# A change to a kernel

A Trainium2 kernel in raw Bass. Each change is traced through the code before it is run; then its result is given, and at the end why.

## The inputs

From the reference program:

~~~python
kernel_name = 'mk_vit_tower_cls_d4_tok_img768_r4_6d49c2'
~~~

The reference program's inputs, by name, type and shape:

~~~text
x: float32 [32, 3, 64, 64]
cls_tok: float32 [1, 1, 192]
L0_tok_W: float32 [192, 768]
L0_tok_b: float32 [192]
L0_attn_wq: float32 [192, 192]
L0_attn_bq: float32 [192]
L0_attn_wk: float32 [192, 192]
L0_attn_bk: float32 [192]
L0_attn_wv: float32 [192, 192]
L0_attn_bv: float32 [192]
L0_attn_wo: float32 [192, 192]
L0_attn_bo: float32 [192]
L0_ffn_gate_w: float32 [192, 16]
L0_ffn_gate_b: float32 [16]
L0_ffn_bias: float32 [16]
L0_ffn_Wu: float32 [16, 192, 128]
L0_ffn_bu: float32 [16, 128]
L0_ffn_Wg: float32 [16, 192, 128]
L0_ffn_bg: float32 [16, 128]
L0_ffn_Wd: float32 [16, 128, 192]
L0_ffn_bd: float32 [16, 192]
L0_ffn_sWu: float32 [192, 128]
L0_ffn_sbu: float32 [128]
L0_ffn_sWg: float32 [192, 128]
L0_ffn_sbg: float32 [128]
L0_ffn_sWd: float32 [128, 192]
L0_ffn_sbd: float32 [192]
L1_attn_w: float32 [1, 576]
L1_ffn_gate_weight: float32 [8, 192]
L1_ffn_gate_bias: float32 [8]
L1_ffn_w1: float32 [8, 128, 192]
L1_ffn_w2: float32 [8, 192, 128]
L1_ffn_w3: float32 [8, 128, 192]
L1_ffn_sw1: float32 [128, 192]
L1_ffn_sw2: float32 [192, 128]
L1_ffn_sw3: float32 [128, 192]
L2_attn_w_qkv: float32 [576, 192]
L2_attn_b_qkv: float32 [576]
L2_attn_w_proj: float32 [192, 192]
L2_attn_b_proj: float32 [192]
L2_ffn_norm_scale: float32 [192]
L2_ffn_gate_w: float32 [16, 192]
L2_ffn_gate_b: float32 [16]
L2_ffn_mlp1_w: float32 [16, 768, 192]
L2_ffn_mlp1_b: float32 [16, 768]
L2_ffn_mlp2_w: float32 [16, 192, 384]
L2_ffn_mlp2_b: float32 [16, 192]
L3_attn_dw_w: float32 [192, 1, 9]
L3_attn_pw_w: float32 [12, 16, 16]
L3_attn_pw_b: float32 [192]
L3_attn_ak_w: float32 [12, 9, 16]
L3_attn_ak_b: float32 [108]
L3_attn_pt_w: float32 [192, 192]
L3_attn_pt_b: float32 [192]
L3_ffn_W1: float32 [8, 768, 192]
L3_ffn_b1: float32 [8, 768]
L3_ffn_W2: float32 [8, 192, 768]
L3_ffn_b2: float32 [8, 192]
L3_ffn_Wr1: float32 [192, 192]
L3_ffn_br1: float32 [192]
L3_ffn_Wr2: float32 [8, 192]
L3_ffn_br2: float32 [8]
~~~

## The kernel

This version passes the check below. Parts that the changes do not touch are left out, as marked.

~~~python
from contextlib import ExitStack
import numpy as np
import concourse.bass as bass
from concourse import mybir
F32 = mybir.dt.float32
F32R = mybir.dt.float32r
BF16 = mybir.dt.bfloat16
I32 = mybir.dt.int32
ALU = mybir.AluOpType
ACT = mybir.ActivationFunctionType
AX = mybir.AxisListType.X
IMAGES, PATCHES = 32, 16
SEQ = PATCHES + 1
TOKENS = IMAGES * SEQ
D = 192
KC = 96
CH = D // KC
PER_TILE = 7
TR = PER_TILE * SEQ
TILES = -(-IMAGES // PER_TILE)
TPAD = TILES * TR
LAST = TOKENS - (TILES - 1) * TR
HALF = TOKENS // 2
FIRST = -(-HALF // TR)
HEADS, HD = 12, 16
HPC = HEADS // CH
TAPS = 9
# ... lines 28 to 36 left out
MOE = [
    dict(kind="silu", n=17, pairs=1, routed=16, top=4, groups=8, top_groups=4, shared=1, bias=True),
    dict(kind="silu", n=9, pairs=1, routed=8, top=2, groups=4, top_groups=2, shared=1, bias=False),
    dict(kind="swiglu", n=16, pairs=3, routed=16, top=4, groups=0, top_groups=0, shared=0, bias=True),
    dict(kind="relu", n=8, pairs=3, routed=8, top=2, groups=0, top_groups=0, shared=0, bias=True),
]
for _m in MOE:
    _m["units"] = 2 * _m["pairs"]
    _m["blocks"] = _m["pairs"] * (2 if _m["kind"] == "relu" else 1)
    _m["tail"] = _m["n"] % 2 == 0
    _m["loops"] = (_m["n"] - 1) // 2
MAXP, MAXB = 3, 6
# ... lines 49 to 61 stand in the diff
    with ExitStack() as ctx:
        def sb(name, shape, dt=F32):
            return ctx.enter_context(nc.sbuf_tensor(name, shape, dt))
        def sem(name):
            return ctx.enter_context(nc.semaphore(name))
        V = {}
        packs = {}
        for p, items in PACKS.items():
            packs[p] = sb(p, [128, sum(c for _, _, c in items)])
            at = 0
            for name, rows, cols in items:
                V[name] = packs[p][:, at:at + cols]
                at += cols
        def v3(name, a):
            return V[name].rearrange("p (a b) -> p a b", a=a)
        maskA = sb("maskA", [128, TR], BF16)
        maskB = sb("maskB", [128, 4 * TR], BF16)
        h = sb("h", [128, TILES, D])
        xhat = sb("xhat", [128, TILES, D])
        xrms = sb("xrms", [128, TILES, D])
        xT = sb("xT", [128, CH, TPAD])
        st = sb("st", [128, TILES, 6])
        mv = sb("mv", [128, TILES, 2])
        nt = sb("nt", [128, 4, 2 * TILES])
        nti = sb("nti", [128, 2 * TILES], I32)
        rope = sb("rope", [128, 2, 2 * D])
        qk = sb("qk", [128, 2, 2 * D])
        qkT = sb("qkT", [128, 2, 2 * CH, TR])
        hidden_or_scores = sb("hidden_or_scores", [128, 2 * MAXB * TOKENS])
        patches = hidden_or_scores[:, 0:IN_CH * (D + TPAD)].rearrange("p (c r) -> p c r", c=IN_CH)
# ... lines 92 to 94 left out
        probT = sb("probT", [128, 2, HEADS, TR])
# ... lines 96 to 102 left out
        uT = sb("uT", [128, CH, TPAD])
# ... lines 104 to 109 left out
        ca = sb("ca", [128, CH, TPAD])
        moved = sb("moved", [128, TAPS, TILES, HEADS])
        rtap = sb("rtap", [128, TILES, HEADS])
        kexp = sb("kexp", [128, TILES, TAPS * HEADS])
        kmx = sb("kmx", [128, TILES, HEADS])
        vtok = sb("vtok", [128, TILES, D])
        conv = sb("conv", [128, D])
        W1 = sb("W1", [128, 2, CH, MAXP * 256])
# ... lines 118 to 124 stand in the diff
        gsig = sb("gsig", [128, 2, HALF])
        lin = sb("lin", [128, 2, HALF])
        cw = sb("cw", [128, TILES, GMAX])
        lg = sb("lg", [128, TILES, 16])
# ... lines 129 to 132 left out
        gpick = sb("gpick", [128, TILES, 8])
        chosen = sb("chosen", [128, TILES, 24])
        largest = sb("largest", [128, TILES, 8])
        s5 = sb("s5", [128, 2, TILES])
        biases = sb("biases", [128, 2, 2 * MAXP])
        lin_bias = sb("lin_bias", [128, 2, MAXP])
        rT = sb("rT", [128, CH, TPAD])
        cwT = sb("cwT", [128, TPAD])
        spare = sb("spare", [128, 1])
        ps = ctx.enter_context(nc.psum_tensor("ps", [128, 8, 512], F32))
        packed = {p: sem("loaded_" + p) for p in PACKS}
        patches_in = [sem(f"patches_in{c}") for c in range(IN_CH)]
        masks_in = sem("masks_in")
        vec = sem("vec_step")
        filled = sem("filled")
        tok_psum = sem("tok_psum")
        ln_ready = sem("ln_ready")
        xT_psum = sem("xT_psum")
# ... lines 151 to 201 left out
        w1_loaded = [sem("w1_loaded0"), sem("w1_loaded1")]
        w1_high = sem("w1_high")
        w1_low = sem("w1_low")
        x_high = sem("x_high")
        x_low = sem("x_low")
# ... lines 207 to 219 left out
        for L, m in enumerate(MOE):
# ... lines 221 to 230 left out
        def weigh(eng, t, part):
            k0, k1 = ((0, TAPS_A), (TAPS_A, TAPS))[part]
            shape = [TR, k1 - k0, HEADS, HD]
            eng.tensor_tensor(prod[0:TR, t % 2, k0:k1, :].rearrange("p k (h d) -> p k h d", d=HD),
                              vtok[0:TR, t, :].rearrange("p (h d) -> p h d", d=HD).unsqueeze(1).broadcast_to(shape),
                              moved[0:TR, k0:k1, t, :].unsqueeze(3).broadcast_to(shape),
                              ALU.mult).then_inc(prod_ready[part], 1)
# ... lines 238 to 247 left out
        def _(sp):
            for c in range(IN_CH):
                sp.dma_start(patches[:, c, :], A["patches"][:, c, :]).then_inc(patches_in[c], 16)
            sp.dma_start(packs["p_tok"][:, :], A["p_tok"][:, :]).then_inc(packed["p_tok"], 16)
            sp.dma_start(packs["p_l0"][:, :], A["p_l0"][:, :]).then_inc(packed["p_l0"], 16)
            def load_first(L, e, b):
                m = MOE[L]
                P = m["pairs"]
                if isinstance(e, int) and e < 2:
# ... lines 257 to 263 stand in the diff
                if m["bias"]:
                    for used in (a_used, b_used):
                        if early:
                            need(sp, used, m["u0"])
                        else:
                            sp.wait_ge(used, (e - 1) * m["units"] + m["u0"])
                    sp.dma_start(biases[:, b, 0:2 * m["pairs"]], A[f"bias_{L}"][e, :, :]).then_inc(biases_loaded[b], 16)
                if early:
                    need(sp, y_psum, m["y0"])
                else:
                    sp.wait_ge(y_psum, (e - 1) * 3 + m["y0"])
                sp.dma_start(W2[:, b, 0:m["blocks"], :], A[f"W2_{L}"][e, :, :, :]).then_inc(w2_loaded[b], 16)
            for L, m in enumerate(MOE):
# ... lines 277 to 280 left out
                if L < 3:
                    p = f"p_l{L + 1}"
                    sp.dma_start(packs[p][:, :], A[p][:, :]).then_inc(packed[p], 16)
# ... lines 284 to 300 left out
            for t in range(TILES):
                sp.wait_ge(h_done, t + 1)
                sp.dma_start(out[t * TR:t * TR + rows(t), :], h[0:rows(t), t, :]).then_inc(stored, 16)
            sp.wait_ge(stored, 16 * TILES)
        @block.tensor
        def _(pe):
            def bank(i, r=TR, c0=0, c1=512):
                return ps[0:r, i, c0:c1]
# ... lines 309 to 318 left out
            def xhat_of(n):
                return xrms if n == 5 else xhat
            def transpose_x(n, t0, t1):
                for t in range(t0, t1):
                    pe.wait_ge(ln_ready, TILES * n + t + 1)
                    before = [p for p in range(t) if x_bank(n, p) == x_bank(n, t)]
                    if before:
# ... lines 326 to 331 stand in the diff
                last.then_inc(xT_psum, 1)
            def attention(a, n):
                wqkv, wo = v3(f"wqkv{a}", CH), v3(f"wo{a}", CH)
# ... lines 335 to 359 left out
                def scores(t):
# ... lines 361 to 364 left out
                    for g in range(3):
                        need(pe, exp_ready, 3 * (g0 + t - 1) + g + 1)
                        for c in range(CH):
                            a0, a1 = max(4 * g, HPC * c), min(4 * g + 4, HPC * c + HPC)
# ... lines 369 to 406 left out
                def transpose_result(t):
                    pe.wait_ge(ln_ready, TILES * (n + 1) + t + 1)
# ... lines 409 to 433 left out
            def trilinear(n):
                def scores(t):
# ... lines 436 to 442 left out
                    for c in range(CH):
                        last = pe.matmul(o, xT[0:KC, c, t * TR:(t + 1) * TR], v3("w2v", CH)[0:KC, c, :],
                                         start=False, stop=(c == 1))
                    last.then_inc(tri_psum, 1)
                def transpose_p(t):
                    pe.wait_ge(tri_exp, t + 1)
                    need(pe, triT_ready, t - 1)
                    pe.transpose(ps[0:TR, (5, 2)[t % 2], 0:TR], prob[0:TR, t % 2, 0, :],
                                 V["ident"][0:TR, 0:TR]).then_inc(triT_psum, 1)
                def outputs(t):
                    pe.wait_ge(triT_ready, t + 1)
                    need(pe, h_added, TILES + t - 1)
                    pe.matmul(bank(t % 2, TR, 0, D), probT[0:TR, t % 2, 0, :], xhat[0:TR, t, :],
                              start=True, stop=True).then_inc(trio_psum, 1)
                transpose_x(n, 0, 2)
                pe.wait_ge(packed["p_l1"], 16)
                scores(0)
                scores(1)
                transpose_x(n, 2, TILES)
# ... lines 462 to 469 left out
            def convolution(n):
                pe.wait_ge(packed["p_l3"], 16)
                ptw = v3("ptw", CH)
# ... lines 473 to 475 left out
                for f in range(2):
                    a0, a1 = image_half(f)
# ... lines 478 to 483 left out
                for f in range(2):
                    a0, a1 = image_half(f)
# ... lines 486 to 517 left out
                for t in range(TILES):
                    need(pe, conv_used, t - 1)
                    for k in range(TAPS):
# ... lines 521 to 524 left out
                        last = pe.matmul(bank(2 + t % 2, TR, 0, D), sh[0:TR, k, :], prod[0:TR, t % 2, k, :],
                                         start=(k == 0), stop=(k == TAPS - 1))
                    last.then_inc(shift_psum, 1)
            def mixture(L, n):
                m = MOE[L]
                P, U, Bk, E = m["pairs"], m["units"], m["blocks"], m["routed"]
# ... lines 531 to 537 stand in the diff
                        for q in range(CH):
                            for f in range(2):
# ... lines 540 to 553 stand in the diff
                def hidden(e, b):
                    pe.wait_ge(w1_low, e * P + (m["q0"] + P))
                    for u in range(U):
                        j, f = u // 2, u % 2
                        first = isinstance(e, int) and e == 0
                        if first and u < 2:
                            pe.wait_ge(x_low, TILES * L + (FIRST, TILES)[f])
                        if not (isinstance(e, int) and m["u0"] + e * U + u < 2):
                            pe.wait_ge(a_used, e * U + (m["u0"] + u - 1))
# ... lines 563 to 573 stand in the diff
                                transpose_x(n, FIRST, TILES)
                            gate_logits()
                def down(e, b, loads):
                    pe.wait_ge(w2_loaded[b], loads * 16)
# ... lines 578 to 605 left out
                if m["bias"]:
# ... lines 607 to 613 left out
                    pe.transpose(bank(7, G, 0, TR), cw[0:TR, 4, 0:G], V["ident"][0:TR, 0:TR]).then_inc(cwT_psum, 1)
# ... lines 615 to 636 left out
            pe.wait_ge(conv_used, TILES)
            mixture(3, 7)
        @block.scalar
        def _(sc_):
# ... lines 641 to 657 stand in the diff
                                 scale=V["w3v"][0:KC, c:c + 1], bias=V["w1v"][0:KC, c:c + 1])
                    if n == 6:
                        for c in range(CH):
                            act_(xpad[0:KC, c, t * PER_TILE:(t + 1) * PER_TILE, PAD:PAD + SEQ],
                                 src[:, c, :].rearrange("p (i s) -> p i s", i=PER_TILE), ACT.Copy).then_inc(pad_ready, 1)
                    last = act_(xT[0:KC, :, a0:a0 + TR], src, ACT.Copy)
# ... lines 664 to 669 left out
            def attention(a, n):
                g0 = TILES * a
                def take_qk(t):
                    sc_.wait_ge(qkT_psum, g0 + t + 1)
                    need(sc_, s_psum, 3 * (g0 + t - 1))
                    act_(qkT[0:KC, t % 2, :, :], ps[0:KC, 2, 0:2 * CH * TR].rearrange("p (c r) -> p c r", c=2 * CH),
                         ACT.Copy).then_inc(qkT_ready, 1)
# ... lines 677 to 694 left out
                def take_p(t):
                    need(sc_, o_psum, g0 + t - 1)
                    sc_.wait_ge(pT_psum, 3 * (g0 + t) + 1)
                    act_(probT[0:TR, t % 2, 0:4, :], ps[0:TR, 6, 0:4 * TR].rearrange("p (c r) -> p c r", c=4),
                         ACT.Copy).then_inc(pT0_ready, 1)
# ... lines 700 to 720 left out
            def trilinear():
                for s in range(TILES + 1):
# ... lines 723 to 727 left out
                    if s >= 1:
# ... lines 729 to 731 left out
                        act_(probT[0:TR, t % 2, 0, :], ps[0:TR, (5, 2)[t % 2], 0:TR], ACT.Copy).then_inc(triT_ready, 1)
            def convolution():
                for t in range(TILES):
                    sc_.wait_ge(vt_psum, t + 1)
                    act_(vtok[0:TR, t, :], ps[0:TR, 6 + t % 2, 0:D], ACT.Copy).then_inc(vt_ready, 1)
                sc_.wait_ge(kern_sub, 1)
                act_(kexp[0:TR, :, :], kexp[0:TR, :, :], ACT.Exp).then_inc(kern_exp, 1)
                for b, (k0, k1) in enumerate(((0, TAPS_A), (TAPS_A, TAPS))):
                    sc_.wait_ge(moved_psum, b + 1)
                    n = (k1 - k0) * TILES * HEADS
                    act_(moved[0:TR, k0:k1, :, :].rearrange("p k t h -> p (k t h)"), ps[0:TR, b, 0:n],
                         ACT.Copy).then_inc(moved_ready, 1)
            def split(L, e, b, j, loads):
                m = MOE[L]
                cols = slice(j * 256, (j + 1) * 256)
                sc_.wait_ge(w1_loaded[b], loads * 16)
                if isinstance(e, int) and e < 2:
# ... lines 749 to 755 stand in the diff
                        split(L, e, 1 - e, j, MOE[L][f"w{1 - e}"] + 1)
            def mixture(L):
                m = MOE[L]
                P, U, E = m["pairs"], m["units"], m["routed"]
                if L == 3:
                    for q in range(CH):
                        for f in range(2):
                            w = TPAD // 2 + f
                            a0 = f * (TPAD // 2)
                            sc_.wait_ge(r_psum, 2 * q + f + 1)
                            act_(rT[0:KC, q, a0:a0 + w], ps[0:KC, 2 + 2 * q + f, 0:w], ACT.Relu,
                                 bias=V["br1"][0:KC, q:q + 1]).then_inc(r_ready, 1)
# ... lines 768 to 770 left out
                def units(e, b, loads, ahead=True):
                    if m["bias"] and m["kind"] != "swiglu":
                        sc_.wait_ge(biases_loaded[b], (loads + m[f"b{b}"]) * 16)
                    for u in range(U):
                        j, f = u // 2, u % 2
                        U0 = m["u0"] + u
                        if m["kind"] == "silu":
# ... lines 778 to 781 left out
                            act_(gate[:, f, :], ps[:, 2 * f, 0:HALF], ACT.Silu, bias=bias).then_inc(a_used, 1)
# ... lines 783 to 786 left out
                        else:
# ... lines 788 to 790 left out
                            act_(gsig[:, f, :], gate[:, f, :], ACT.Sigmoid, scale=1.702).then_inc(sig_ready, 1)
# ... lines 792 to 802 left out
                if m["bias"]:
# ... lines 804 to 806 left out
                    act_(cwT[0:G, 0:4 * TR], ps[0:G, 7, 0:4 * TR], ACT.Copy).then_inc(cwT_ready, 1)
                    sc_.wait_ge(cwT_psum, 2 * at + 2)
                    act_(cwT[0:G, 4 * TR:5 * TR], ps[0:G, 7, 0:TR], ACT.Copy).then_inc(cwT_ready, 1)
# ... lines 810 to 812 left out
            sc_.wait_ge(packed["p_l1"], 16)
# ... lines 814 to 831 left out
        def _(pool):
            pool.memset(vpad_all[:, :], 0.0).then_inc(filled, 1)
            pool.memset(xpad[:, :, :, :], 0.0).then_inc(filled, 1)
            def attention(a):
                g0 = TILES * a
                def mask_keys(t):
                    pool.wait_ge(qkT_ready, g0 + t + 1)
                    pool.tensor_tensor(kmask[0:KC, t % 2, HPC:, :],
                                       qkT[0:KC, t % 2, CH + 1, :].unsqueeze(1).broadcast_to([KC, HPC, TR]),
                                       V["hmask"][0:KC, :].unsqueeze(2).broadcast_to([KC, HPC, TR]),
                                       ALU.mult).then_inc(kmask_ready[1], 1)
                def normalise(t):
                    pool.wait_ge(rowsum_ready, g0 + t + 1)
                    p = prob[0:TR, t % 2, :, :]
                    pool.tensor_tensor(p, p, rowsum[0:TR, t % 2, :].unsqueeze(2).broadcast_to([TR, HEADS, TR]),
                                       ALU.mult).then_inc(prob_ready, 1)
# ... lines 848 to 857 left out
                    need(pool, shift_psum, t - 1)
                    weigh(pool, t, 1)
            def split(L, e, b, j):
# ... lines 861 to 868 stand in the diff
                        split(L, e, 1 - e, j)
            def mixture(L):
                m = MOE[L]
                P, U = m["pairs"], m["units"]
                def units(e, b, ahead=True):
                    for u in range(U):
                        j, f = u // 2, u % 2
                        if m["kind"] == "swiglu":
                            pool.wait_ge(sig_ready, e * U + (u + 1))
                            pool.tensor_tensor(gsig[:, f, :], gate[:, f, :], gsig[:, f, :],
                                               ALU.mult).then_inc(glu_ready, 1)
# ... lines 880 to 891 left out
            pool.tensor_copy(maskA[:, :], V["same_q"]).then_inc(masks_in, 1)
            pool.tensor_copy(maskB[:, :], V["same_k"]).then_inc(masks_in, 1)
# ... lines 894 to 902 left out
            pool.tensor_tensor(fold[0:KC, :, :], v3("pww", CH)[0:KC, 1, :].unsqueeze(1).broadcast_to([KC, TAPS, KC]),
                               v3("dww", CH)[0:KC, 1, :].unsqueeze(2).broadcast_to([KC, TAPS, KC]),
                               ALU.mult).then_inc(folded, 1)
# ... lines 906 to 909 left out
        def _(dve):
            steps = [0]
            def link(ins):
                steps[0] += 1
                ins.then_inc(vec, 1)
                dve.wait_ge(vec, steps[0])
            tt, ts, stt = dve.tensor_tensor, dve.tensor_scalar, dve.scalar_tensor_tensor
# ... lines 917 to 927 left out
            def statistics(t0, t1):
                for t in range(t0, t1):
                    last = dve.bn_stats(st[0:TR, t, :], h[0:TR, t, :])
                link(last)
                for t in range(t0, t1):
                    dve.bn_aggr(mv[0:TR, t, :], st[0:TR, t, :]).then_inc(vec, 1)
                    steps[0] += 1
            def low_tokens(L, t0, t1):
# ... lines 936 to 943 stand in the diff
                if n == 5:
                    x, rstd = nt[0:TR, 2, 0:2], nt[0:TR, 3, 0:2]
                    ts(x[:, 0:1], mv[0:TR, t0:t1, 1], EPS, -0.5, ALU.add, ALU.mult)
                    link(ts(x[:, 1:2], mv[0:TR, t0:t1, 1], -0.5 * (1 + EPS), -0.5 * EPS * EPS, ALU.mult, ALU.add))
                    rsqrt(rstd, x, 0, 2)
                    ts(xrms[0:TR, t0, :], h[0:TR, t0, :], mv[0:TR, t0, 0:1], rstd[:, 1:2],
                       ALU.subtract, ALU.mult).then_inc(ln_ready, 1)
                    link(ts(xhat[0:TR, t0, :], h[0:TR, t0, :], mv[0:TR, t0, 0:1], rstd[:, 0:1],
                            ALU.subtract, ALU.mult))
                    link(tt(h[0:TR, t0, :], h[0:TR, t0, :], xhat[0:TR, t0, :], ALU.add))
                    return
                link(ts(x, mv[0:TR, t0:t1, 1], EPS, -0.5, ALU.add, ALU.mult))
                rsqrt(rstd, x, t0, t1)
                for t in range(t0, t1):
                    ts(xhat[0:TR, t, :], h[0:TR, t, :], mv[0:TR, t, 0:1], rstd[:, t - t0:t - t0 + 1],
                       ALU.subtract, ALU.mult).then_inc(ln_ready, 1)
            def attention(a, n):
                g0 = TILES * a
                cos = V[f"cos{a}"][0:TR, :].unsqueeze(1).broadcast_to([TR, 2 * HEADS, HD])
                sin = V[f"sin{a}"][0:TR, :]
                def rotate(t):
                    src = ps[0:TR, 0, 0:2 * D].rearrange("p (g d) -> p g d", d=HD)
# ... lines 966 to 968 left out
                    tt(r0, src, cos, ALU.mult)
# ... lines 970 to 976 left out
                    tt(qk[0:TR, t % 2, :], rope[0:TR, 0, :], rope[0:TR, 1, :], ALU.add).then_inc(rope_ready, 1)
                    dve.wait_ge(rope_ready, g0 + t + 1)
                def mask_keys(t):
                    dve.wait_ge(qkT_ready, g0 + t + 1)
                    tt(kmask[0:KC, t % 2, 0:HPC, :],
                       qkT[0:KC, t % 2, CH, :].unsqueeze(1).broadcast_to([KC, HPC, TR]),
                       V["hmask"][0:KC, :].unsqueeze(2).broadcast_to([KC, HPC, TR]), ALU.mult).then_inc(kmask_ready[0], 1)
                def maxima(t):
                    for g in range(4):
# ... lines 986 to 991 left out
                        if g >= 1:
                            dve.wait_ge(vec, steps[0] - (g < 3))
                            ts(nbias[0:TR, t % 2, 4 * g - 4:4 * g], smax[0:TR, 4 * g - 4:4 * g], -HD ** -0.5, None,
                               ALU.mult).then_inc(smax_ready, 1)
# ... lines 996 to 998 left out
                def take_p(t):
                    need(dve, o_psum, g0 + t - 1)
                    for g in (1, 2):
                        dve.wait_ge(pT_psum, 3 * (g0 + t) + g + 1)
                        dve.tensor_copy(probT[0:TR, t % 2, 4 * g:4 * g + 4, :],
                                        ps[0:TR, 6 + g % 2, 0:4 * TR].rearrange("p (c r) -> p c r", c=4)).then_inc(pT_ready, 1)
                def take_o(t):
                    dve.wait_ge(o_psum, g0 + t + 1)
                    need(dve, proj_psum, g0 + t)
                    dve.tensor_copy(oT[0:KC, :, :],
                                    ps[0:KC, 1, 0:CH * TR].rearrange("p (c r) -> p c r", c=CH)).then_inc(o_ready, 1)
                def add(t):
                    dve.wait_ge(proj_psum, g0 + t + 1)
                    tt(h[0:TR, t, :], ps[0:TR, 2, 0:D], h[0:TR, t, :], ALU.add).then_inc(h_added, 1)
# ... lines 1013 to 1037 left out
            def trilinear():
                def add(t):
                    dve.wait_ge(trio_psum, t + 1)
                    link(dve.reciprocal(rsum[0:TR, t:t + 1], psumr[0:TR, t:t + 1]))
                    stt(out=h[0:TR, t, :], in0=ps[0:TR, t % 2, 0:D], scalar=rsum[0:TR, t:t + 1],
                        in1=h[0:TR, t, :], op0=ALU.mult, op1=ALU.add).then_inc(h_added, 1)
# ... lines 1044 to 1057 left out
            def convolution():
                dve.wait_ge(pad_ready, CH * TILES)
                dst = dwc[0:KC, 0, :].rearrange("p (i s) -> p i s", s=SEQ)
                w = v3("dww", CH)[0:KC, 0, :]
                link(ts(dst, xpad[0:KC, 0, :, 0:SEQ], w[:, 0:1], None, ALU.mult))
                for k in range(1, TAPS):
                    ins = stt(out=dst, in0=xpad[0:KC, 0, :, k:k + SEQ], scalar=w[:, k:k + 1], in1=dst,
# ... lines 1065 to 1067 left out
                ins.then_inc(dw_ready, 1)
                dve.wait_ge(xT_ready, 7 * TILES)
                for i, (c, f) in enumerate(((1, 0), (1, 1), (0, 0), (0, 1))):
                    a0, a1 = image_half(f)
                    dve.wait_ge(pw_psum, i + 1)
                    stt(out=ca[0:KC, c, a0:a1], in0=ps[0:KC, 2 * c + f, 0:a1 - a0], scalar=V["pwb"][0:KC, c:c + 1],
                        in1=xT[0:KC, c, a0:a1], op0=ALU.add, op1=ALU.mult).then_inc(ca_ready, 1)
                dve.wait_ge(kern_psum, 1)
                def logits(t):
# ... lines 1077 to 1092 left out
                def add(t):
                    dve.wait_ge(shift_psum, t + 1)
                    tt(conv[0:TR, :].rearrange("p (h d) -> p h d", d=HD),
                       ps[0:TR, 2 + t % 2, 0:D].rearrange("p (h d) -> p h d", d=HD),
                       rtap[0:TR, t, :].unsqueeze(2).broadcast_to([TR, HEADS, HD]), ALU.mult).then_inc(conv_used, 1)
# ... lines 1098 to 1115 left out
            def choose(s, N, top, dst):
# ... lines 1117 to 1127 left out
                link(ts(dst, field[:, :, 0:N], MARK, None, ALU.is_equal))
            def wide(x, N):
                return x.unsqueeze(2).broadcast_to([TR, TILES, N])
            def gating(L, meanwhile):
                m = MOE[L]
                E = m["routed"]
                c0 = m["shared"]
# ... lines 1135 to 1141 stand in the diff
                    link(ins)
                    link(dve.tensor_reduce(mx, l, AX, ALU.max))
                    tt(s, l, wide(mx, E), ALU.subtract).then_inc(gate_in, 1)
                meanwhile()
                if L >= 2:
                    choose(l, E, m["top"], p)
                    dve.wait_ge(gate_out, L + 1)
                    link(tt(r, s, p, ALU.mult))
                    link(dve.tensor_reduce(sm, r, AX, ALU.add))
                    link(dve.reciprocal(sm, sm))
                    tt(cw[0:TR, :, 0:E], r, wide(sm, E), ALU.mult).then_inc(cw_ready, 1)
# ... lines 1153 to 1173 left out
                if L == 0:
                    stt(out=out_, in0=p, scalar=2.5, in1=s, op0=ALU.mult, op1=ALU.mult).then_inc(cw_ready, 1)
                else:
# ... lines 1177 to 1180 left out
                    tt(out_, r, wide(sm, E), ALU.mult).then_inc(cw_ready, 1)
                dve.wait_ge(cw_ready, L + 1)
            def mixture(L):
                m = MOE[L]
                P, U = m["pairs"], m["units"]
                if m["shared"]:
                    link(dve.memset(cw[:, :, 0:1], 1.0))
                def units(e, b, loads):
                    if m["bias"]:
                        dve.wait_ge(biases_loaded[b], (loads + m[f"b{b}"]) * 16)
                    if m["kind"] == "swiglu":
                        ts(lin_bias[:, b, :], biases[:, b, 1::2], 1.0, None, ALU.add).then_inc(lin_bias_ready, 1)
                        dve.wait_ge(lin_bias_ready, e + 1)
                    def last_factor(u):
                        j, f = u // 2, u % 2
                        dve.wait_ge(glu_ready, e * U + (u + 1))
                        stt(out=act[:, b, j, f * HALF:(f + 1) * HALF], in0=lin[:, f, :], scalar=-6.0,
                            in1=gsig[:, f, :], op0=ALU.max, op1=ALU.mult).then_inc(act_ready, 1)
                    for u in range(U):
                        j, f = u // 2, u % 2
                        U0 = m["u0"] + u
                        if m["kind"] == "silu":
                            dve.wait_ge(a_used, e * U + (U0 + 1))
                            bias = biases[:, b, 2 * j + 1:2 * j + 2] if m["bias"] else 0.0
                            stt(out=act[:, b, j, f * HALF:(f + 1) * HALF], in0=ps[:, 2 * f + 1, 0:HALF], scalar=bias,
                                in1=gate[:, f, :], op0=ALU.add, op1=ALU.mult).then_inc(b_used, 1)
# ... lines 1207 to 1267 left out
            dve.memset(xT[96:97, :, :], 1.0).then_inc(filled, 1)
            dve.memset(oT[96:97, :, :], 1.0).then_inc(filled, 1)
            dve.memset(rT[96:97, :, :], 1.0).then_inc(filled, 1)
# ... lines 1271 to 1283 left out
            dve.wait_ge(packed["p_l1"], 16)
# ... lines 1285 to 1294 left out
def chunks(w, bias=None):
    n = w.shape[1]
    o = np.zeros((97, CH, n), w.dtype)
    o[0:KC] = w.reshape(CH, KC, n).transpose(1, 0, 2)
# ... lines 1299 to 1304 stand in the diff
    cos, sin = np.cos(ang).astype(np.float32), np.sin(ang).astype(np.float32)
    return np.concatenate([cos, cos], 1), np.concatenate([-sin, sin], 1)
def layout(I):
    f = np.float32
    S = {}
    x = I["x"].reshape(IMAGES, 3, 4, 16, 4, 16).transpose(1, 3, 5, 0, 2, 4).reshape(768, IMAGES, PATCHES)
    pt = np.zeros((768, TILES * PER_TILE, SEQ), f)
# ... lines 1312 to 1318 left out
    S["tokb"] = np.zeros((128, D), f)
    S["tokb"][0] = I["L0_tok_b"]
    S["tokb"][1] = I["cls_tok"].reshape(D)
    S["ident"] = np.eye(128, dtype=f)
    S["wqkv0"] = chunks(np.concatenate([I["L0_attn_wq"].T, I["L0_attn_wk"].T, I["L0_attn_wv"].T], 1),
                        np.concatenate([I["L0_attn_bq"], I["L0_attn_bk"], I["L0_attn_bv"]]))
    S["wo0"] = chunks(I["L0_attn_wo"].T, I["L0_attn_bo"])
    frac = 2.0 * np.arange(4, dtype=f) / HD
# ... lines 1327 to 1346 stand in the diff
    ak = np.zeros((97, CH, TAPS, HPC), f)
    for c in range(CH):
        for i in range(HPC):
            hh = c * HPC + i
            pw[i * HD:(i + 1) * HD, c, i * HD:(i + 1) * HD] = I["L3_attn_pw_w"][hh].T
            ak[i * HD:(i + 1) * HD, c, :, i] = I["L3_attn_ak_w"][hh].T
            ak[KC, c, :, i] = I["L3_attn_ak_b"].reshape(HEADS, TAPS)[hh]
    S["pww"] = pw.reshape(KC, CH * KC)
    S["akw"] = ak.reshape(97, CH * TAPS * HPC)
    S["pwb"] = I["L3_attn_pw_b"].reshape(CH, KC).T
    S["ptw"] = chunks(I["L3_attn_pt_w"].T, I["L3_attn_pt_b"])
    l = np.arange(TR)
# ... lines 1359 to 1365 stand in the diff
    same = (l[None, :] // SEQ == np.arange(PER_TILE)[:, None]).astype(f)
    mA, mB = np.zeros((128, TR), f), np.zeros((128, TR), f)
    mA[0:PER_TILE], mA[PER_TILE] = same, 1
    mB[0:PER_TILE], mB[PER_TILE] = same * BIG, -BIG
    S["same_q"], S["same_k"] = mA, np.tile(mB, (1, 4))
    O = {"patches": patches}
    for p, items in PACKS.items():
        blob = np.zeros((128, sum(c for _, _, c in items)), f)
        at = 0
        for name, rows, cols in items:
            blob[0:rows, at:at + cols] = S[name]
            at += cols
# ... lines 1378 to 1384 stand in the diff
        return np.concatenate([s[None], w])
    a0 = with_shared(I["L0_ffn_sWu"], I["L0_ffn_Wu"]).transpose(0, 2, 1)
    g0 = with_shared(I["L0_ffn_sWg"], I["L0_ffn_Wg"]).transpose(0, 2, 1)
    O["W1_0"] = up(np.stack([a0, g0], 1)[:, None])
    O["W2_0"] = down(with_shared(I["L0_ffn_sWd"], I["L0_ffn_Wd"]))
    a1 = with_shared(I["L1_ffn_sw1"], I["L1_ffn_w1"])
    g1 = with_shared(I["L1_ffn_sw3"], I["L1_ffn_w3"])
    O["W1_1"] = up(np.stack([a1, g1], 1)[:, None])
# ... lines 1393 to 1404 left out
def kernel(**inputs):
# ... lines 1406 to 1409 left out
    A = {k: nc.dram_tensor(k + "_dram", a.shape, mybir.dt.from_np(a.dtype), kind="ExternalInput").ap()
# ... lines 1411 to 1415 left out
~~~

## The check

Each version is built for the chip and then run in the instruction-level simulator with its race detector on. The run must end, and the outputs must be finite and agree with the reference within bounds. A version can fail by a data race, a semaphore race, a deadlock, NaN or inf, wrong values, a read of memory that it has not written, or a refusal by the build. The simulator fills memory that was never written with NaN and refuses most reads of bytes that still belong to an earlier tile. The race detector takes semaphore waits and drains, with what follows from them, as order. Queue order serves between TensorE's matmuls and transposes, except in the row-tile case below; on another engine it does not order a compute instruction's write after an earlier compute instruction's read, whatever the distance. It also counts as data races, when nothing orders them, two engines on one PSUM bank and 32-partition quadrant, reads included; two matmuls from different row tiles of one tiling mode into one bank and quadrant; and two Pool instructions in which different Q7 cores both read or both write the same 16 partitions, the cores being counted from each operand's start partition. A wait on an engine's compute instruction covers its earlier compute instructions. Most reads of SBUF or PSUM bytes last written under another tensor's name are refused, padding included.

## Change 1, to the kernel above

~~~diff
--- before.py
+++ after.py
@@ -49,13 +49,13 @@
 PACKS = {
     "p_tok": [("ind", 128, TPAD), ("tokb", 128, D), ("ident", 128, 128)],
     "p_l0": [("wqkv0", 97, CH * 3 * D), ("wo0", 97, CH * D), ("cos0", 128, HD), ("sin0", 128, HD),
-             ("same_q", 128, TR), ("same_k", 128, 4 * TR), ("hmask", KC, HPC), ("gw0", 97, CH * 16), ("gb0", 128, 16),
+             ("same_q", 128, TR), ("same_k", 128, 4 * TR), ("hmask", KC, HPC), ("gw0", 128, CH * 16), ("gwb0", 128, 16), ("gb0", 128, 16),
              ("b2_0", 17, D)],
-    "p_l1": [("w1v", KC, CH), ("w2v", KC, CH * TR), ("w3v", KC, CH), ("gw1", 97, CH * 8), ("gb1", 128, 8)],
+    "p_l1": [("w1v", KC, CH), ("w2v", KC, CH * TR), ("w3v", KC, CH), ("gw1", 128, CH * 8), ("gb1", 128, 8)],
     "p_l2": [("wqkv1", 97, CH * 3 * D), ("wo1", 97, CH * D), ("cos1", 128, HD), ("sin1", 128, HD),
-             ("nscale", KC, CH), ("gw2", 97, CH * 16), ("b2_2", 16, D)],
+             ("nscale", 128, CH), ("gw2", 128, CH * 16), ("gwb2", 128, 16), ("b2_2", 16, D)],
     "p_l3": [("dww", KC, CH * TAPS), ("pww", KC, CH * KC), ("pwb", KC, CH), ("akw", 97, CH * TAPS * HPC),
-             ("ptw", 97, CH * D), ("shift", TR, TAPS * TR), ("wr1", KC, CH * D), ("br1", KC, CH),
+             ("ptw", 97, CH * D), ("shift", TR, TAPS * TR), ("wr1", 128, CH * D), ("br1", KC, CH),
              ("gw3", 97, CH * 8), ("b2_3", 8, D)],
 }
 def vit_tower(nc, A, out):
@@ -118,7 +118,8 @@
         W1h = sb("W1h", [128, 2, CH, MAXP * 256], F32R)
         W1l = sb("W1l", [128, 2, CH, MAXP * 256], F32R)
         xh = sb("xh", [128, CH, TOKENS], F32R)
-        xl = sb("xl", [128, CH, TOKENS], F32R)
+        xl = sb("xl", [128, TOKENS], F32R)
+        xm = sb("xm", [128, CH, TPAD])
         W2 = sb("W2", [128, 2, MAXB, D])
         act = hidden_or_scores[:, :].rearrange("p (b q r) -> p b q r", b=2, q=MAXB)
         gate = sb("gate", [128, 2, HALF])
@@ -257,7 +258,7 @@
                     need(sp, w1_low, m["q0"])
                 else:
                     sp.wait_ge(w1_low, (e - 1) * P + m["q0"])
-                sp.dma_start(W1[0:KC, b, :, 0:P * 256], A[f"W1_{L}"][e, :, :, :]).then_inc(w1_loaded[b], 16)
+                sp.dma_start(W1[:, b, :, 0:P * 256], A[f"W1_{L}"][e, :, :, :]).then_inc(w1_loaded[b], 16)
             def load_rest(L, e, b):
                 m = MOE[L]
                 early = isinstance(e, int) and e < 2
@@ -326,6 +327,12 @@
                         pe.wait_ge(xT_ready, TILES * n + before[-1] + 1)
                     transpose_tile(n, t, x_bank(n, t))
             def transpose_tile(n, t, b):
+                x = xhat_of(n)[0:TR, t, :]
+                if n % 2:
+                    pe.transpose(ps[:, b, 0:TR], x[:, 0:128], V["ident"][0:TR, 0:TR])
+                    pe.transpose(ps[:, b, TR:2 * TR], x[:, 128:D].unsqueeze(1).broadcast_to([TR, 2, D - 128]),
+                                 V["ident"][0:TR, 0:TR]).then_inc(xT_psum, 1)
+                    return
                 for c in range(CH):
                     last = pe.transpose(ps[0:KC, b, c * TR:(c + 1) * TR],
                                         xhat_of(n)[0:TR, t, c * KC:(c + 1) * KC], V["ident"][0:TR, 0:TR])
@@ -531,7 +538,7 @@
                 gw = v3(f"gw{L}", CH)
                 pe.wait_ge(packed[f"p_l{L}"], 16)
                 def gate_logits():
-                    src = xT
+                    src, depth = xm, (128, D - 128)
                     pe.wait_ge(xT_ready, TILES * (n + 1))
                     if L == 3:
                         wr1 = v3("wr1", CH)
@@ -540,14 +547,14 @@
                                 w = TPAD // 2 + f
                                 a0 = f * (TPAD // 2)
                                 for c in range(CH):
-                                    last = pe.matmul(bank(2 + 2 * q + f, KC, 0, w), wr1[0:KC, c, q * KC:(q + 1) * KC],
-                                                     xT[0:KC, c, a0:a0 + w], start=(c == 0), stop=(c == 1))
+                                    last = pe.matmul(bank(2 + 2 * q + f, KC, 0, w), wr1[0:depth[c], c, q * KC:(q + 1) * KC],
+                                                     xm[0:depth[c], c, a0:a0 + w], start=(c == 0), stop=(c == 1))
                                 last.then_inc(r_psum, 1)
                         pe.wait_ge(r_ready, 4)
-                        src = rT
+                        src, depth = rT, (KC, KC + 1)
                     for t in range(TILES):
                         for c in range(CH):
-                            k = KC + c
+                            k = depth[c]
                             last = pe.matmul(bank(7, TR, t * 16, t * 16 + E), src[0:k, c, t * TR:(t + 1) * TR],
                                              gw[0:k, c, :], start=(c == 0), stop=(c == 1))
                     last.then_inc(gate_psum, 1)
@@ -563,11 +570,12 @@
                             pe.wait_ge(b_used, e * U + (m["u0"] + u - 1))
                         for ab in range(2):
                             col = (2 * j + ab) * 128
-                            for c in range(CH):
-                                for q, (w, x) in enumerate(((W1h, xh), (W1h, xl), (W1l, xh))):
-                                    last = pe.matmul(bank(2 * f + ab, 128, 0, HALF), w[0:KC, b, c, col:col + 128],
-                                                     x[0:KC, c, f * HALF:(f + 1) * HALF],
-                                                     start=(c == 0 and q == 0), stop=(c == 1 and q == 2))
+                            passes = ((W1h, 0, 128, xh[:, 0, :]), (W1h, 0, 128, xl[:, :]), (W1l, 0, 128, xh[:, 0, :]),
+                                      (W1h, 1, 128, xh[:, 1, :]), (W1l, 1, 64, xh[:, 1, :]))
+                            for q, (w, c, k, x) in enumerate(passes):
+                                last = pe.matmul(bank(2 * f + ab, 128, 0, HALF), w[0:k, b, c, col:col + 128],
+                                                 x[0:k, f * HALF:(f + 1) * HALF],
+                                                 start=(q == 0), stop=(q == len(passes) - 1))
                         last.then_inc(hid_psum, 1)
                         if first and u == 0:
                             if L in (1, 3):
@@ -641,17 +649,18 @@
             act_ = sc_.activation
             def take_tile(n, t, b):
                 sc_.wait_ge(xT_psum, TILES * n + t + 1)
-                src = ps[0:KC, b, 0:CH * TR].rearrange("p (c r) -> p c r", c=CH)
+                src = ps[0:128 if n % 2 else KC, b, 0:CH * TR].rearrange("p (c r) -> p c r", c=CH)
                 r = rows(t)
                 a0 = t * TR
                 if n == 5:
                     for c in range(CH):
-                        scale = V["nscale"][0:KC, c:c + 1]
-                        act_(xh[0:KC, c, a0:a0 + r], src[:, c, 0:r], ACT.Copy, scale=scale)
-                        last = act_(xT[0:KC, c, a0:a0 + TR], src[:, c, :], ACT.Copy, scale=scale)
+                        scale = V["nscale"][:, c:c + 1]
+                        act_(xh[:, c, a0:a0 + r], src[:, c, 0:r], ACT.Copy, scale=scale)
+                        last = act_(xm[:, c, a0:a0 + TR], src[:, c, :], ACT.Copy, scale=scale)
+                elif n % 2:
+                    act_(xh[:, :, a0:a0 + r], src[:, :, 0:r], ACT.Copy)
+                    last = act_(xm[:, :, a0:a0 + TR], src, ACT.Copy)
                 else:
-                    if n % 2:
-                        act_(xh[0:KC, :, a0:a0 + r], src[:, :, 0:r], ACT.Copy)
                     if n == 2:
                         for c in range(CH):
                             act_(uT[0:KC, c, a0:a0 + TR], src[:, c, :], ACT.Identity,
@@ -749,7 +758,7 @@
                     need(sc_, hid_psum, m["u0"])
                 else:
                     sc_.wait_ge(hid_psum, (e - 2) * m["units"] + (m["u0"] + 2 * j + 2))
-                act_(W1h[0:KC, b, :, cols], W1[0:KC, b, :, cols], ACT.Copy).then_inc(w1_high, 1)
+                act_(W1h[:, b, :, cols], W1[:, b, :, cols], ACT.Copy).then_inc(w1_high, 1)
             def first_splits(L):
                 for e in range(2):
                     for j in range(MOE[L]["pairs"]):
@@ -861,8 +870,8 @@
                 m = MOE[L]
                 cols = slice(j * 256, (j + 1) * 256)
                 pool.wait_ge(w1_high, e * m["pairs"] + (m["q0"] + j + 1))
-                pool.tensor_tensor(W1l[0:KC, b, :, cols], W1[0:KC, b, :, cols],
-                                   W1h[0:KC, b, :, cols].bitcast(F32), ALU.subtract).then_inc(w1_low, 1)
+                pool.tensor_tensor(W1l[:, b, :, cols], W1[:, b, :, cols],
+                                   W1h[:, b, :, cols].bitcast(F32), ALU.subtract).then_inc(w1_low, 1)
             def first_splits(L):
                 for e in range(2):
                     for j in range(MOE[L]["pairs"]):
@@ -936,8 +945,9 @@
                 for t in range(t0, t1):
                     dve.wait_ge(xT_ready, TILES * (2 * L + 1) + t + 1)
                     a0, a1 = t * TR, t * TR + rows(t)
-                    tt(xl[0:KC, :, a0:a1], xT[0:KC, :, a0:a1], xh[0:KC, :, a0:a1].bitcast(F32),
-                       ALU.subtract).then_inc(x_low, 1)
+                    tt(xl[:, a0:a1], xm[:, 0, a0:a1], xh[:, 0, a0:a1].bitcast(F32), ALU.subtract)
+                    low = xh[64:128, 1, a0:a1]
+                    tt(low, xm[64:128, 1, a0:a1], low.bitcast(F32), ALU.subtract).then_inc(x_low, 1)
             def layernorm(n, t0, t1):
                 dve.wait_ge(vec, steps[0])
                 x, rstd = nt[0:TR, 2, t0:t1], nt[0:TR, 3, t0:t1]
@@ -1135,7 +1145,11 @@
                 dve.wait_ge(gate_psum, L + 1)
                 l, s, r, p = lg[0:TR, :, 0:E], sc[0:TR, :, 0:E], sr[0:TR, :, 0:E], pick[0:TR, :, 0:E]
                 mx, sm = s5[0:TR, 0, :], s5[0:TR, 1, :]
-                ins = dve.tensor_copy(l, ps[0:TR, 7, 0:16 * TILES].rearrange("p (t e) -> p t e", e=16)[:, :, 0:E])
+                logits = ps[0:TR, 7, 0:16 * TILES].rearrange("p (t e) -> p t e", e=16)[:, :, 0:E]
+                if L in (0, 2):
+                    ins = tt(l, logits, V[f"gwb{L}"][0:TR, :].unsqueeze(1).broadcast_to([TR, TILES, E]), ALU.add)
+                else:
+                    ins = dve.tensor_copy(l, logits)
                 if L == 1:
                     ins.then_inc(gate_in, 1)
                 else:
@@ -1299,6 +1313,8 @@
     if bias is not None:
         o[KC, CH - 1] = bias
     return o.reshape(97, CH * n)
+def mixed(w):
+    return np.stack([w[0:128], np.concatenate([w[128:D], w[128:D]])], 1)
 def rope_table(inv):
     pos = (np.arange(128) % SEQ).astype(np.float32)
     ang = (pos[:, None] * inv[None, :].astype(np.float32)).astype(np.float32)
@@ -1327,20 +1343,22 @@
     inv0 = np.concatenate([1.0 / (f(10000.0) ** frac), np.zeros(4, f)]).astype(f)
     S["cos0"], S["sin0"] = rope_table(inv0)
     S["hmask"] = np.repeat(np.eye(HPC, dtype=f), HD, 0)
-    S["gw0"] = chunks(I["L0_ffn_gate_w"], I["L0_ffn_gate_b"])
+    S["gw0"] = mixed(I["L0_ffn_gate_w"]).reshape(128, CH * 16)
+    S["gwb0"] = np.broadcast_to(I["L0_ffn_gate_b"], (128, 16))
     S["gb0"] = np.broadcast_to(I["L0_ffn_bias"], (128, 16))
     S["b2_0"] = np.concatenate([I["L0_ffn_sbd"][None], I["L0_ffn_bd"]])
     for i, name in enumerate(["w1v", "w2v", "w3v"]):
         S[name] = I["L1_attn_w"][0, i * D:(i + 1) * D].reshape(CH, KC).T
     S["w2v"] = np.repeat(S["w2v"], TR, 1)
-    S["gw1"] = chunks(I["L1_ffn_gate_weight"].T)
+    S["gw1"] = mixed(I["L1_ffn_gate_weight"].T).reshape(128, CH * 8)
     S["gb1"] = np.broadcast_to(I["L1_ffn_gate_bias"], (128, 8))
     S["wqkv1"] = chunks(I["L2_attn_w_qkv"].T, I["L2_attn_b_qkv"])
     S["wo1"] = chunks(I["L2_attn_w_proj"].T, I["L2_attn_b_proj"])
     inv1 = (1.0 / f(10000.0) ** (np.arange(0, HD, 2, dtype=f) / HD)).astype(f)
     S["cos1"], S["sin1"] = rope_table(inv1)
-    S["nscale"] = I["L2_ffn_norm_scale"].reshape(CH, KC).T
-    S["gw2"] = chunks(I["L2_ffn_gate_w"].T, I["L2_ffn_gate_b"])
+    S["nscale"] = mixed(I["L2_ffn_norm_scale"])
+    S["gw2"] = mixed(I["L2_ffn_gate_w"].T).reshape(128, CH * 16)
+    S["gwb2"] = np.broadcast_to(I["L2_ffn_gate_b"], (128, 16))
     S["b2_2"] = I["L2_ffn_mlp2_b"]
     S["dww"] = I["L3_attn_dw_w"].reshape(CH, KC, TAPS).transpose(1, 0, 2).reshape(KC, CH * TAPS)
     pw = np.zeros((KC, CH, KC), f)
@@ -1359,7 +1377,7 @@
     sh = np.stack([(l[:, None] == l[None, :] + k - PAD) & (l[:, None] // SEQ == l[None, :] // SEQ)
                    for k in range(TAPS)], 1)
     S["shift"] = sh.astype(f).reshape(TR, TAPS * TR)
-    S["wr1"] = chunks(I["L3_ffn_Wr1"].T)[0:KC]
+    S["wr1"] = mixed(I["L3_ffn_Wr1"].T).reshape(128, CH * D)
     S["br1"] = I["L3_ffn_br1"].reshape(CH, KC).T
     S["gw3"] = chunks(I["L3_ffn_Wr2"].T, I["L3_ffn_br2"])
     S["b2_3"] = I["L3_ffn_b2"]
@@ -1378,7 +1396,7 @@
         O[p] = blob
     def up(pairs):
         e, p = pairs.shape[:2]
-        return np.ascontiguousarray(pairs.reshape(e, p * 256, CH, KC).transpose(0, 3, 2, 1))
+        return np.ascontiguousarray(mixed(pairs.reshape(e, p * 256, D).transpose(2, 0, 1)).transpose(2, 0, 1, 3))
     def down(w):
         return np.ascontiguousarray(w.reshape(w.shape[0], -1, 128, D).transpose(0, 2, 1, 3))
     def with_shared(s, w):
~~~

### Trace

1. Hunks in order.
- PACKS: `gw0/1/2`, `nscale`, `wr1` get 128 rows; `gwb0` and `gwb2` are new, 16 columns each.
- Buffers: `xl` loses its chunk dimension; `xm` [128, 2, 595] F32 is new.
- sp: W1 load covers 128 partitions, semaphores unchanged.
- `transpose_tile`: odd n does a 128-column transpose and a doubled 64-column one, in bank b.
- `gate_logits`: source `xm`, depths 128 and 64; `rT` with 96 and 97 for L == 3.
- `hidden`: five passes replace six, in banks 2f+ab.
- ACT `take_tile`: odd n writes `xh` and `xm` on 128 partitions; `W1h` on 128.
- Pool: `W1l` on 128.
- DVE `low_tokens`: `xl` from chunk 0, and `xh[64:128, 1]` overwritten.
- Gating: bias added for L 0 and 2.
- Host: `mixed`, packs, `up`.

2. Host layout. `mixed(w)` stacks `w[0:128]` and `w[128:192]` twice on axis 1, giving (128, 2, ...). For `gw0`, (192,16) becomes (128,2,16), reshaped to (128,32), which fits `CH * 16`. A vector `nscale` becomes (128,2). `wr1` becomes (128,2,192), or 384 columns, equal to `CH * D`. `up`: (e, p*256, 192) transposed is (192, e, p256), mixed is (128,2,e,p256), and `transpose(2, 0, 1, 3)` gives (e,128,2,p256). The DMA target `W1[:, b, :, 0:P*256]` has shape (128,2,P256). The shapes agree.

3. Does the arithmetic still make the full product? Let chunk 0 be features 0..127, and chunk 1 features 128..191 in rows 0..63 and again in 64..127. Chunk 0 gets Wh·xh, Wh·xl and Wl·xh. Chunk 1 at depth 128 gives Wh·xh from rows 0..63 and Wh·low from rows 64..127, provided `xh[64:128,1]` holds the low part. `(W1l, 1, 64, xh[:, 1, :])` gives Wl·xh over rows 0..63 only. These are the same three terms per feature as before, none doubled. `start=(q == 0)` and `stop` at q = 4 bound one group per bank.

4. Gate depth: chunk 1 of `xm` holds doubled features, so depth 128 would count them twice. `depth = xm, (128, D - 128)` gives 64, so each counts once. For L == 3, `wr1[0:depth[c], c, ...]` pairs with `xm[0:depth[c], c, ...]`; then `src, depth = rT, (KC, KC + 1)` matches `gw3`, still made by `chunks` with its bias in row 96, and `rT[96:97]` is memset to 1. The ones row is gone for L 0 and 2. The new `tt(l, logits, V[f"gwb{L}"]...)` adds the bias; E is 16 in both, matching the 16 columns. L == 1 had no bias in `chunks(...)`. Values hold.

5. Transpose output. x[:, 0:128] with K = 119 gives ps[0:128, b, 0:119]; the second fills columns 119..237 on 128 partitions, its input being [119, 2, 64] with a zero step. Bank use is 238 of 512 columns. Could the second transpose's flag harm the first? A clear touches bits, not data, and nothing accumulates there. A zero step on a read operand repeats a source. Whether the builder's transpose takes a three-dimensional input is not printed; the encoding has later element steps along the partition, so nothing in the hardware rules refuses it. The increment sits on the second transpose, and matmuls complete in program order.

6. Quadrant 3 of bank b is now written by PE and read by ACT. Can a neighbour collide there alone? Printed users of the banks start at partition 0, with TR or 128 rows, so any that reaches quadrant 3 also covers quadrants 0..2, where the old transpose already needed ordering. `x_bank` is left out; the bank choice is unchanged.

7. `low_tokens`, L = 0, t = 0: DVE waits xT_ready ≥ 6 (TILES = 5, n = 1). ACT wrote `xh[:, :, 0:119]` then `xm`, whose instruction is `last`; a wait on it covers the earlier one. DVE writes `xl[:, 0:119]`, then reads xm and xh on 64:128 and writes xh there in place, element for element. The two DVE instructions share no written bytes: the first reads xh chunk 0, the second writes chunk 1. The inputs of each start in the same quadrant (0, then 2), so there is no hang case. t = 4: a0 = 476, rows 68, a1 = 544, the end of `xh`. `x_low` on the second covers the first.

8. Does PE read `xh[64:128,1]` before DVE changed it? In `hidden`, u = 0 waits x_low ≥ 5L+3, and f = 0 reads tokens 0..271, inside tiles 0..2 (357). u = 1 waits 5L+5. Later e and u follow these on PE. For L = 1 and 3 the rest of the transposes come after u = 0; ACT and DVE then write columns from 357 on, apart from the 0..271 PE reads. Gate logits read `xm`, not the altered `xh`, after `pe.wait_ge(xT_ready, TILES * (n + 1))`.

9. Reuse across layers. ACT writes xh and xm for n = 3 after xT_psum ≥ 16, a PE increment issued after all layer 0 matmuls and logits; PE had waited x_low = 5, covering DVE's reads of xm and write of xh. DVE's new `xl` follows that ACT write. The order is closed. xT is now written at n = 0, 2, 4, 6 only; its readers (attention, trilinear, convolution's `xT_ready, 7 * TILES`) want even n. `xT[96:97]` remains from the memset.

10. First writes: `xm` is written to a0+TR for every tile, so all 595 columns exist before `w` = 297 and 298 are read. W1 rows 96..127 come from the DMA before W1h (`w1_loaded`) and W1l (`w1_high`). `nscale` has 128 loaded rows. `gwb` is read by DVE after `gate_psum`, and PE waited `packed[f"p_l{L}"]` before that, so the load is ordered.

11. Legality: the gating add has one PSUM input and one SBUF. Depth 64 and depth 128 both start at row 0, so they are not two row tiles of one tiling mode. F32R outputs come from ACT and DVE as before. Pool touches SBUF only, with aligned 128-partition operands.

12. Space: xm adds 4760 bytes, xl drops 2176, and the biases add 128: +2712 per partition. Several buffers are left out, so the total cannot be formed; this remains a modest doubt.

13. Weighing: no fault was found in values, order or coverage. The riskiest access is the in-place write of `xh[64:128, 1]`, closed by `.then_inc(x_low, 1)` and `pe.wait_ge(x_low, ...)`. Residual doubts are SBUF space and the broadcast transpose input. The version is expected to pass.

Verdict before the run: it passes the check (chance of passing: 82 in 100).

### Result

The version was refused by the build.

~~~text
AssertionError: matmul: the stationary operand (lhsT) lowers to [[960, 119], [0, 2], [1, 64]], which must be a [K, M] pattern with exactly one free dimension (got 3 dims including the partition dim); slice or rearrange lhsT so its free dims merge (the compiler back end: "RHS AP can only have one free dimension")
  line 635, in _: attention(0, 0)
  line 428, in attention: transpose_result(s - 3)
  line 418, in transpose_result: transpose_tile(n + 1, t, 7)
  line 333, in transpose_tile: pe.transpose(ps[:, b, TR:2 * TR], x[:, 128:D].unsqueeze(1).broadcast_to([TR, 2, D - 128]),
~~~

## Trying a fix

The refusal is in the second transpose that change 1 adds for odd n. The data is the stationary operand: `x[:, 128:D]` broadcast to [119, 2, 64] is the message's [[960, 119], [0, 2], [1, 64]], where 960 is TILES * D, the partition step of `xhat`. A zero step and a unit step cannot merge, and lhsT must have one free dimension. Step 5 raised the input's shape as a doubt and then let it through. A repair must still put features 128..191 in rows 0..63 and 64..127. Transposing the contiguous columns 64..191 places them in rows 64..127; a later 64-column transpose replaces rows 0..63. Both outputs start at partition 0, so no column offset is needed. No other stationary slice that the change adds has two free dimensions.

~~~diff
--- before.py
+++ after.py
@@ -331,5 +331,6 @@
                 if n % 2:
                     pe.transpose(ps[:, b, 0:TR], x[:, 0:128], V["ident"][0:TR, 0:TR])
-                    pe.transpose(ps[:, b, TR:2 * TR], x[:, 128:D].unsqueeze(1).broadcast_to([TR, 2, D - 128]),
+                    pe.transpose(ps[:, b, TR:2 * TR], x[:, D - 128:D], V["ident"][0:TR, 0:TR])
+                    pe.transpose(ps[0:D - 128, b, TR:2 * TR], x[:, 128:D],
                                  V["ident"][0:TR, 0:TR]).then_inc(xT_psum, 1)
                     return
~~~

Each stationary slice now has one unit-step dimension. The last transpose overwrites rows 0..63 in TensorE queue order, on the same row tile, and its `xT_psum` increment covers the other two, so counts stay. The overwrite rests on a transpose starting afresh, as bank reuse already requires. The build got past every buffer allocation, so space is settled. A fault hidden in the later, still unbuilt instructions remains the main risk. Chance of passing: 85 in 100.

The patched version passed the check.

The run confirms the repair: the operand is built, and the outputs agree with the reference within bounds. It also settles the SBUF space that step 12 left open. Nothing was run on a chip. The patch cures the fault and keeps the change whole. It gives up a two-transpose tile: odd n takes a third transpose, and rows 0..63 of the second column block are written twice. No other printed place needs mending.

## Why change 1 failed

`pe.transpose` makes its data operand the stationary one. The Trainium skill's TensorE page gives a transpose as `out = in.T @ identity` and a matmul as `lhsT.T @ rhs`. The limit to one free dimension comes from the build's message. Before the change the operand was `xhat_of(n)[0:TR, t, c * KC:(c + 1) * KC]`, a single unit-step run, so the rule was met at every transpose there.

On a chip. The build refuses this version, so no program exists and nothing reaches a chip.

The trace in hindsight. Step 5 went wrong. It raised the right question and then closed with "nothing in the hardware rules refuses it". That rested on the general form of an operand, with later element steps along the partition. That general form was taken as permission for the stationary operand.

The transpose formula showed which operand the data would be, and the printed line showed a zero step beside a unit step, which cannot flatten. Step 11 listed operand legality and skipped this transpose, the one new TensorE operand with a broadcast. Its sentence that F32R outputs come from ACT and DVE also leaves out Pool, which writes the F32R buffer `W1l` before the change and after it. Step 13 named the broadcast input only as a residual doubt and ranked the in-place write of `xh` above it. The patched version keeps that write and passes.

Step 6 also said that the printed users of the banks have TR or 128 rows. Some have KC rows, such as `bank(2 + 2 * q + f, KC, 0, w)`, and `ps[0:G, 7, 0:4 * TR]` has G rows. Those with KC rows stop at quadrant 2, so its conclusion is not affected. The sums of step 12 recount correctly: 4760 − 2176 + 128 = 2712 bytes.

To carry over. When a change gives a PE transpose or a matmul's `lhsT` a broadcast, rearranged or multi-axis view, write out its [step, count] pairs and check that the free dimensions merge into one. A zero-step repeat of a run longer than one element does not merge.
